# A change to a kernel

A Trainium2 kernel in raw Bass. Each change is traced through the code before it is run; then its result is given, and at the end why.

## The inputs

From the reference program:

~~~python
kernel_name = 'mk_audio_tower_d1_tok_aud1d256_r4_f6013a'
~~~

The reference program's inputs, by name, type and shape:

~~~text
x: float32 [16, 4000]
L0_attn_Wq: float32 [64, 512]
L0_attn_Wk: float32 [64, 512]
L0_attn_Wv: float32 [64, 512]
L0_attn_Wo: float32 [512, 64]
L0_ffn_sW1: float32 [64, 64]
L0_ffn_sb1: float32 [64]
L0_ffn_sW2: float32 [64, 128]
L0_ffn_sb2: float32 [128]
L0_ffn_sW3: float32 [128, 64]
L0_ffn_sb3: float32 [64]
L0_ffn_eW1: float32 [4, 64, 128]
L0_ffn_eb1: float32 [4, 128]
L0_ffn_eW2: float32 [4, 128, 64]
L0_ffn_eb2: float32 [4, 64]
L0_ffn_eW3: float32 [4, 64, 64]
L0_ffn_eb3: float32 [4, 64]
L0_ffn_gW: float32 [64, 4]
L0_ffn_gb: float32 [4]
~~~

## The kernel

This version passes the check below. Parts that the changes do not touch are left out, as marked.

~~~python
from contextlib import ExitStack
import numpy as np
import concourse.bass as bass
from concourse import mybir
ALU = mybir.AluOpType
ACT = mybir.ActivationFunctionType
F32 = mybir.dt.float32
F16 = mybir.dt.float16
I32 = mybir.dt.int32
AX_X = mybir.AxisListType.X
NB, NS = 16, 4000
UP, WIN = 4, 64
HOP = WIN // UP
NW = (UP * (NS - 1) + 1 - WIN) // WIN + 1
P = (NW + 1) // 2
TAP = 2 * HOP + 3
NBIN = WIN // 2 + 1
F, H, E = WIN, 8, 4
R = F // 2
NG = NB // 2
TB = 2 * P
TG = 2 * TB
QSCALE = 64.0
SCORE_SCALE = float(F) ** 0.5 / QSCALE
ALPHA, BETA = 0.12, 0.9
HEAD_BANK = (2, 3, 5, 6, 4, 7, 5, 4)
EPS = 1e-5
def columns(sizes):
    at, out = 0, {}
    for name, n in sizes:
        out[name] = (at, at + n)
        at += n
    return out, at
CF, NCF = columns([("interp", 128), ("ident", 128), ("dft", 128), ("fold4", 128), ("minus_low", 1)])
CH, NCH = columns([("ident", 128), ("spread", 4 * 128)])
WA, NWA = columns([("q", H * F), ("k", H * F), ("v", H * F), ("o", H * F)])
WF, NWF = columns([("w1", E * 128 + 128), ("gate", E), ("w2", E * F), ("w2s", 128), ("w3", 3 * F),
                   ("b1", E + 1), ("b2", 3), ("gb", E), ("b3", 2 * F)])
NV = 4 * E + 2
# ... lines 40 to 77 left out
def build(nc, x, cf_in, ch_in, wa_in, wf_in, out, y_dram):
    with ExitStack() as ctx:
        def sb(name, shape, dt=F32):
            return ctx.enter_context(nc.sbuf_tensor(name, shape, dt))
        def sem(name):
            return ctx.enter_context(nc.semaphore(name))
# ... lines 84 to 111 left out
        XT = sb("XT", [128, 3, TG], F16)
        YP = sb("YP", [128, 2, 2, 2, TG], F16)
        YS = sb("YS", [128, 3, H, TG], F16)
        probs = sb("probs", [P, 3, 4, TB])
        ZS = sb("ZS", [128, 2, 2, TG])
        AO = sb("AO", [128, TB])
# ... lines 118 to 127 left out
        b3s = sb("b3s", [2 * NV, 2 * F], F16)
        gt = sb("gt", [P, 5, NB, E])
        gs = sb("gs", [P, 8, NB])
        w16 = sb("w16", [P, NB, 2 * NV], F16)
        WT = sb("WT", [2 * NV, NB, P], F16)
        H2r = sb("H2r", [128, 2, 2, TG])
        FO = sb("FO", [128, 2, TB])
        res = sb("res", [P, 2, 2, 2, F])
        ps = ctx.enter_context(nc.psum_tensor("ps", [128, 8, 512], F32))
        def half_bank(n, rows, tiles):
            return ps[0:rows, n, :].bitcast(F16)[:, 0:tiles * 128].rearrange("p (t n) -> p t n", t=tiles)
# ... lines 139 to 149 left out
        xn_pool = sem("xn_pool")
        xs0_done, xs_pool, half_set, square_done, rstd_done = (
            sem(s) for s in ("xs0_done", "xs_pool", "half_set", "square_done", "rstd_done"))
        xt_mm, xt_cp, y_mm, y_hi, y_lo = (sem(s) for s in ("xt_mm", "xt_cp", "y_mm", "y_hi", "y_lo"))
        y_out = [sem(f"y_out{i}") for i in range(2)]
# ... lines 155 to 157 left out
        ao_mm, ao_cp, ta_mm, h2_done = (sem(s) for s in ("ao_mm", "ao_cp", "ta_mm", "h2_done"))
        mirrored, packed = sem("mirrored"), sem("packed")
        ln_dve, ln_pool, x2s_done, x2t_mm, x2t_cp = (sem(s) for s in ("ln_dve", "ln_pool", "x2s_done", "x2t_mm", "x2t_cp"))
        w1_split, gate_mm, gate_dve, gate_act, b3_hi = (
            sem(s) for s in ("w1_split", "gate_mm", "gate_dve", "gate_act", "b3_hi"))
# ... lines 163 to 167 left out
        block = ctx.enter_context(nc.Block())
        first, others, third, later = slice(0, 8), slice(8, 2 * NB), slice(8, 12), slice(12, 2 * NB)
        unit_of = [(bb, half) for bb in range(2) for half in range(2)]
        @block.sync
        def _(sp):
            for q in range(4):
                cols = slice(4 * q * P, 4 * (q + 1) * P)
                sp.wait_ge(pad_set, q + 1)
                sp.dma_start(tapsT[0:TAP, cols], x[:, cols]).then_inc(taps_in[q], 16)
            sp.dma_start(wf[:], wf_in).then_inc(ffn_w_in, 16)
            for g in range(1, NG):
                stage = y_dram[g % 3]
                for k in range(2):
                    for hl, ready in enumerate((y_hi, y_lo)):
                        sp.wait_ge(ready, 2 * g + k - 1)
                        if g >= 4 and k == 0 and hl == 0:
                            sp.wait_ge(y_in[g % 3], 32 * ((g - 1) // 3))
                        dst = bass.AP(stage.tensor, stage.offset + (hl * H + 4 * k) * TG,
                                      [[TG, 4], [2 * H * TG, R], [1, TG]])
                        sp.dma_start(dst, YP[:, g % 2, hl, k, :]).then_inc(y_out[g % 2], 16)
                sp.wait_ge(y_out[g % 2], 64 * ((g + 1) // 2))
                if g >= 3:
                    sp.wait_ge(s_mm, 8 * (g - 2))
                for hl in range(2):
                    src = bass.AP(stage.tensor, stage.offset + hl * H * TG,
                                  [[0, 2], [2 * H * TG, R], [1, H * TG]])
                    sp.dma_start(YS[64 * hl:64 * hl + 64, g % 3].rearrange("p h n -> p (h n)"), src,
                                 max_dma_last_dim=8192).then_inc(y_in[g % 3], 16)
            for g in range(NG):
                sp.wait_ge(res_done, g + 1)
                for bb in range(2):
                    b = 2 * g + bb
                    sp.dma_start(out[b, 0:NW - 1, :].rearrange("(p c) f -> p c f", c=2),
                                 res[0:P - 1, g % 2, bb]).then_inc(out_done[g % 2], 16)
                sp.dma_start(out[2 * g:2 * g + 2, NW - 1, :].rearrange("(a b) f -> a b f", a=1),
                             res[P - 1:P, g % 2, :, 0, :]).then_inc(out_done[g % 2], 16)
            for k in range(2):
                sp.wait_ge(out_done[k], 48 * (NG // 2))
        @block.tensor
        def _(pe):
            mm = nc.tensor.matmul
            def keep_warm(count):
                for _ in range(count):
                    mm(ps[:, 0, :], warm[:, 0:128], warm[:], start=True, stop=True)
# ... lines 212 to 250 left out
            def x_transpose(g):
# ... lines 252 to 260 left out
                if g >= 5:
                    pe.wait_ge(x2t_cp, g - 4)
                xt = half_bank(7, 128, 4)
                for i in range(4):
                    t = nc.tensor.transpose(xt[:, i, 0:P], xs[:, 4 * g + i, :], ident16[0:P, 0:P])
                t.then_inc(xt_mm, 1)
            def y_project(g, k):
                pe.wait_ge(xt_cp, g + 1)
                if g == 1 and k == 0:
                    pe.wait_ge(packed, 1)
                    pe.wait_ge(yd_lo, 4)
                else:
                    pe.wait_ge(y_lo, 2 * g + k - 2)
                mm(ps[:, 6, 0:TG], scoreP[:, 4 * k:4 * k + 4, :].rearrange("p h f -> p (h f)"), XT[:, g % 3, :],
                   start=True, stop=True).then_inc(y_mm, 1)
            def y_direct(h):
                if h == 0:
                    pe.wait_ge(xt_cp, 1)
                    pe.wait_ge(wprod_cp, 4)
                if h == 5:
                    pe.wait_ge(xt_cp, 2)
                if h >= 6:
                    pe.wait_ge(yd_lo, 3 if h == 6 else 5)
                mm(ps[:, HEAD_BANK[h], 0:TG], scoreW[:, h].rearrange("p r f -> p (r f)"), XT[:, 0, :],
                   start=True, stop=True).then_inc(yd_mm, 1)
            def scores(n):
                g, t = divmod(n, 8)
                (bb, half), cj = unit_of[t // 2], t % 2
                if g > 0 and t == 0:
                    pe.wait_ge(y_in[g % 3], 32 * ((g - 1) // 3 + 1))
                if n >= 2:
# ... lines 292 to 300 left out
            def mix(n):
# ... lines 302 to 305 left out
                pe.wait_ge(s_act, n + 1)
                if cj == 0 and 4 * g + u >= 2:
                    pe.wait_ge(z_cp, 4 * g + u - 1)
                if n == 0:
                    pe.wait_ge(yd_lo, H)
                for hh in range(4):
                    last = mm(ps[R * hh:R * hh + R, 4 + half, bb * TB:(bb + 1) * TB],
                              xn[0:keys, 4 * g + 2 * bb + cj, :], probs[0:keys, n % 3, hh, :],
                              start=(cj == 0), stop=(cj == 1))
                last.then_inc(z_mm, 1)
            def attn_out(g):
                pe.wait_ge(z_cp, 4 * g + 4)
                for c in range(2):
                    for half in range(2):
                        z = ZS[:, g % 2, half, :].rearrange("p (b c n) -> p b c n", b=2, c=2)[:, :, c, :]
                        last = mm(ps[F * c:F * c + F, 7, 0:TB].rearrange("p (b n) -> p b n", b=2),
                                  outW[:, half, :], z, start=(half == 0), stop=(half == 1))
                last.then_inc(ao_mm, 1)
            def attn_out_T(g):
                pe.wait_ge(ao_cp, g + 1)
                for bb in range(2):
                    last = nc.tensor.transpose(ps[0:P, 7, bb * 128:(bb + 1) * 128], AO[:, bb * P:(bb + 1) * P], ident)
                last.then_inc(ta_mm, 1)
            def x2_transpose(g):
                pe.wait_ge(x2s_done, g + 1)
                pe.wait_ge(h2_done, min(g + 2, NG))
                xt = half_bank(7, 128, 4)
                for i in range(4):
                    last = nc.tensor.transpose(xt[:, i, 0:P], x2s[:, g % 2, i, :], ident16[0:P, 0:P])
                last.then_inc(x2t_mm, 1)
            def gates(r):
                bank = 6 + r
                if r == 0:
                    pe.wait_ge(w1_split, 2)
                    pe.wait_ge(y_lo, 2 * NG - 2)
                pe.wait_ge(x2t_cp, 4 * r + 4)
                G0 = E * 128 + 128
                for i in range(NB):
                    row = NB * r + i
                    for k, w in enumerate((w1h, w1l)):
                        last = mm(ps[0:P, bank, i * E:(i + 1) * E], X2T[:, row // 4, (row % 4) * P:(row % 4 + 1) * P],
                                  w[:, G0:G0 + E], start=(k == 0), stop=(k == 1))
                last.then_inc(gate_mm, 1)
            def routing_T(r):
                pe.wait_ge(route_done, r + 1)
                wt = half_bank(6 + r, 2 * NV, 8)
                for b in range(8):
                    last = nc.tensor.transpose(wt[:, b, 0:P], w16[:, 8 * r + b, :], ident16[0:P, 0:P])
                last.then_inc(wt_mm, 1)
            pe.wait_ge(act1, 6)
# ... lines 356 to 360 left out
            for n in range(8 * NG):
# ... lines 362 to 374 left out
                if n in (7, 8):
                    y_project(2, n - 7)
                if t == (3 if g == 1 else 0) and 1 <= g < NG - 2:
                    x_transpose(g + 2)
                if t == (4 if g == 1 else 1) and 1 <= g < NG - 2:
                    y_project(g + 2, 0)
                if t == (5 if g == 1 else 3) and 1 <= g < NG - 2:
                    y_project(g + 2, 1)
                if t == (4 if g == 1 else 2) and g >= 1:
                    if g + 2 < NG:
                        pe.wait_ge(xt_cp, g + 3)
                    else:
                        pe.wait_ge(x2t_cp, g - 2)
                    attn_out(g - 1)
                if t == (7 if g == 1 else 4) and g >= 1:
                    attn_out_T(g - 1)
                if t == 6 and g >= 2:
                    x2_transpose(g - 2)
                if n == 8 * (NG - 2) + 1:
                    gates(0)
            for n in (8 * NG - 2, 8 * NG - 1):
                mix(n)
            def layer1(g, e):
                n = (E + 1) * g + e
                if n >= 3:
                    pg, pu = divmod(n - 3, E + 1)
                    if pu < 3:
                        pe.wait_ge(l1_act, 3 * pg + pu + 1)
                    else:
                        pe.wait_ge(l1_dve, 2 * pg + pu - 2)
                for k, w in enumerate((w1h, w1l)):
                    last = mm(ps[:, n % 3, 0:TG], w[:, e * 128:(e + 1) * 128], X2T[:, g, :],
                              start=(k == 0), stop=(k == 1))
                last.then_inc(l1_mm, 1)
            def layer2(g, k):
                n = 3 * g + k
                if n >= 2:
                    pe.wait_ge(l2_act, n - 1)
                if k < 2:
                    pe.wait_ge(l1_act, 3 * g + (2, 3)[k])
                    if k == 1:
                        pe.wait_ge(l1_dve, 2 * g + 1)
                    for j in range(2):
                        e = 2 * k + j
                        last = mm(ps[F * j:F * j + F, 3 + n % 2, 0:TG],
                                  wf[:, WF["w2"][0] + e * F:WF["w2"][0] + (e + 1) * F], H1[:, g % 2, e, :],
                                  start=True, stop=True)
                else:
                    pe.wait_ge(l1_dve, 2 * g + 2)
                    last = mm(ps[:, 3 + n % 2, 0:TG], wf[:, slice(*WF["w2s"])], H1[:, g % 2, E, :],
                              start=True, stop=True)
                last.then_inc(l2_mm, 1)
            def spread(g, k):
                m = 2 * g + k
                if g % 4 == 0 and k == 0:
                    pe.wait_ge(wt_cp, g // 4 + 1)
                if m >= 1:
                    pe.wait_ge(mix_done, m)
                for c in range(2):
                    at = CH["spread"][0] + (2 * k + c) * 128
                    o = ps[:, 5, 0:TG].rearrange("p (b c n) -> p b c n", b=2, c=2)[:, :, c, :]
                    last = mm(o, ch[0:2 * NV, at:at + 128], WT[:, 2 * g:2 * g + 2, :], start=True, stop=True)
                last.then_inc(wb_mm, 1)
            def layer3(g):
                pe.wait_ge(mix_done, 2 * g + 2)
                pe.wait_ge(l2_act, 3 * g + 3)
                if g >= 1:
                    pe.wait_ge(res_done, g)
                for c in range(2):
                    o = ps[F * c:F * c + F, 6, 0:TB].rearrange("p (b n) -> p b n", b=2)
                    mm(o, b3s[:, c * F:(c + 1) * F], WT[:, 2 * g:2 * g + 2, :], start=True, stop=False)
                for k in range(3):
                    for c in range(2):
                        o = ps[F * c:F * c + F, 6, 0:TB].rearrange("p (b n) -> p b n", b=2)
                        r = H2[:, g % 2, k, :].rearrange("p (b c n) -> p b c n", b=2, c=2)[:, :, c, :]
                        last = mm(o, wf[:, WF["w3"][0] + k * F:WF["w3"][0] + (k + 1) * F], r,
                                  start=False, stop=(k == 2))
                last.then_inc(l3_mm, 1)
            def result_T(g):
                pe.wait_ge(fo_cp, g + 1)
                for bb in range(2):
                    last = nc.tensor.transpose(ps[0:P, 6, bb * 128:(bb + 1) * 128],
                                               FO[:, g % 2, bb * P:(bb + 1) * P], ident)
                last.then_inc(to_mm, 1)
            pe.wait_ge(w1_split, 3)
            pe.wait_ge(s_act, 8 * NG)
            for e in range(3):
                layer1(0, e)
            pe.wait_ge(x2t_cp, NG - 2)
            attn_out(NG - 1)
            for e in range(3, E + 1):
                layer1(0, e)
            routing_T(0)
            for g in range(NG + 2):
                if g < NG:
                    layer2(g, 0)
                    if g == 4:
                        routing_T(1)
                    spread(g, 0)
                if g == 0:
                    attn_out_T(NG - 1)
                if g + 1 < NG:
                    layer1(g + 1, 0)
                if g < NG:
                    layer2(g, 1)
                if g + 1 < NG:
                    layer1(g + 1, 1)
                if g < NG:
                    spread(g, 1)
                if g >= 2:
                    result_T(g - 2)
                if g + 1 < NG:
                    layer1(g + 1, 2)
                if g < NG:
                    layer2(g, 2)
                if g == 0:
                    x2_transpose(NG - 2)
                if g == 1:
                    x2_transpose(NG - 1)
                    gates(1)
                if g + 1 < NG:
                    layer1(g + 1, 3)
                if 1 <= g <= NG:
                    layer3(g - 1)
                if g + 1 < NG:
                    layer1(g + 1, 4)
        def parts(rows):
            n = rows.stop - rows.start
            xr = xs[:, rows, :].rearrange("p t (k a r) -> p t k a r", k=2, a=2)
            return xr[:, :, :, 0, :], xr[:, :, :, 1, :], xn[:, rows, :].unsqueeze(2).broadcast_to([P, n, 2, R])
        dve1_at = {}
        gate_at = {}
        class Steps:
            def __init__(self, eng, s):
                self.eng, self.s, self.n = eng, s, 0
            def done(self, ins):
                ins.then_inc(self.s, 1)
                self.n += 1
                return self.n
            def wait(self, n=None):
                self.eng.wait_ge(self.s, self.n if n is None else n)
        @block.vector
        def _(dve):
            v = nc.vector
            for q in range(4):
                v.memset(tapsT[:, 4 * q * P:4 * (q + 1) * P], 0.0).then_inc(pad_set, 1)
            r = 0.5 ** 0.5
            for q in range(3):
                cols = slice(4 * q * P, 4 * (q + 1) * P)
                dve.wait_ge(gsq_done, q + 1)
                v.tensor_scalar(poly[:, cols], ps[:, 4 + q, 0:4 * P], 1.3, r, ALU.add, ALU.mult).then_inc(poly_dve, 1)
                dve.wait_ge(poly_dve, 2 * q + 1)
                v.tensor_tensor(poly[:, cols], poly[:, cols], poly[:, cols], ALU.mult).then_inc(poly_dve, 1)
            dve.wait_ge(poly_act, 1)
            dve.wait_ge(gauss_done, 4)
            v.tensor_tensor(poly[:, 12 * P:], poly[:, 12 * P:], gauss[:, 12 * P:], ALU.add).then_inc(sum_dve, 1)
            st = Steps(dve, dve1)
            halves = (slice(0, NB), slice(NB, 2 * NB))
            def wide(row, rows, n, of=stat):
                return of[:, row, rows].unsqueeze(2).broadcast_to([P, rows.stop - rows.start, n])
            for i, rows in enumerate(halves):
                dve.wait_ge(sq_done, 2 * i + 2)
                dve1_at["power", rows.start] = st.done(
                    v.tensor_tensor(spec2[:, rows, 1:NBIN - 1], spec2[:, rows, 1:NBIN - 1],
                                    spec2[:, rows, NBIN:F], ALU.add))
            for i, rows in enumerate((first, others)):
                dve.wait_ge(act1, i + 1)
                dve1_at["peak", rows.start] = st.done(
                    v.tensor_reduce(stat[:, 0, rows], mag[:, rows, :], AX_X, ALU.max))
                if rows == first:
                    st.wait()
                    dve1_at["over"] = st.done(
                        v.scalar_tensor_tensor(masked[:, rows, :], wide(0, rows, NBIN), -ALPHA, mag[:, rows, :],
                                               ALU.mult, ALU.add))
            def mask(rows):
                st.wait(st.done(v.tensor_tensor(masked[:, rows, :], masked[:, rows, :], mag[:, rows, :], ALU.mult)))
                dve1_at["dist", rows.start] = st.done(
                    v.scalar_tensor_tensor(dist[:, rows, :], wide(0, rows, NBIN), -BETA, masked[:, rows, :],
                                           ALU.mult, ALU.add))
            def clip(rows):
                st.done(v.scalar_tensor_tensor(masked[:, rows, :], wide(0, rows, NBIN), BETA, masked[:, rows, :],
                                               ALU.mult, ALU.min))
            dve.wait_ge(act1, 3)
# ... lines 558 to 561 left out
            def soft_minimum(rows):
                st.wait(st.done(v.tensor_tensor(tok[:, rows, 0:NBIN], masked[:, rows, :], dist[:, rows, :], ALU.add)))
                dve1_at["token", rows.start] = st.n
            def total(rows, of):
                st.done(v.tensor_tensor(norm[:, 1, rows], of[:, rows, 0], of[:, rows, R], ALU.add))
                st.wait(st.done(v.tensor_reduce(norm[:, 0, rows], of[:, rows, 0:NBIN], AX_X, ALU.add)))
                st.wait(st.done(v.scalar_tensor_tensor(norm[:, 2, rows], norm[:, 0, rows], 2.0, norm[:, 1, rows],
                                                       ALU.mult, ALU.subtract)))
            def centre(rows):
                dve1_at["centred", rows.start] = st.done(
                    v.scalar_tensor_tensor(mag[:, rows, :], wide(2, rows, NBIN, norm), -1.0 / F,
                                           tok[:, rows, 0:NBIN], ALU.mult, ALU.add))
            def variance(rows):
                total(rows, masked)
                dve1_at["variance", rows.start] = st.done(
                    v.tensor_scalar(norm[:, 3, rows], norm[:, 2, rows], 1.0 / F, EPS, ALU.mult, ALU.add))
            st.wait()
            dve.wait_ge(act1, 6)
            soft_minimum(first)
            total(first, tok)
            centre(first)
            st.wait()
            st.wait(st.done(v.tensor_tensor(masked[:, first, :], mag[:, first, :], mag[:, first, :], ALU.mult)))
            variance(first)
            dve.wait_ge(act1, 7)
            mask(others)
            rows = slice(0, 4)
            dve.wait_ge(rstd_done, 1)
            st.wait(st.done(v.tensor_tensor(xn[:, rows, :], mag[:, rows, 0:R], wide(4, rows, R, norm), ALU.mult)))
            high, low, twice = parts(rows)
            st.wait(st.done(v.tensor_copy(high, twice)))
            v.tensor_tensor(low, twice, high, ALU.subtract).then_inc(xs0_done, 1)
            dve.wait_ge(wprod_cp, 2)
            for k in range(2):
                v.scalar_tensor_tensor(scoreW[F:128, 4 * k:4 * k + 4].rearrange("p h r f -> p (h r f)"),
                                       ps[F:128, 4 + k, :], QSCALE,
                                       scoreW[F:128, 4 * k:4 * k + 4].rearrange("p h r f -> p (h r f)"),
                                       ALU.mult, ALU.subtract).then_inc(wprod_cp, 1)
            def x_take(g):
                dve.wait_ge(xt_mm, g + 1)
                if g >= 3:
                    dve.wait_ge(s_mm, 8 * (g - 2))
                v.tensor_copy(XT[:, g % 3, :].rearrange("p (t n) -> p t n", t=4),
                              half_bank(7, 128, 4)[:, :, 0:P]).then_inc(xt_cp, 1)
            def y_take(g, k):
                m = 2 * g + k - 2
                dve.wait_ge(y_mm, m + 1)
                if g >= 3:
                    dve.wait_ge(y_out[g % 2], 64 * ((g - 1) // 2))
                v.tensor_copy(YP[:, g % 2, 0, k, :], ps[:, 6, 0:TG]).then_inc(y_hi, 1)
                dve.wait_ge(y_hi, m + 1)
                v.tensor_tensor(YP[:, g % 2, 1, k, :], ps[:, 6, 0:TG], YP[:, g % 2, 0, k, :],
                                ALU.subtract).then_inc(y_lo, 1)
            def z_take(g, u):
                bb, half = unit_of[u]
                dve.wait_ge(z_mm, 8 * g + 2 * u + 2)
                if g >= 2:
                    dve.wait_ge(ao_mm, g - 1)
                v.tensor_copy(ZS[:, g % 2, half, bb * TB:(bb + 1) * TB],
                              ps[:, 4 + half, bb * TB:(bb + 1) * TB]).then_inc(z_cp, 1)
            def ao_take(g):
                dve.wait_ge(ao_mm, g + 1)
                if g >= 1:
                    dve.wait_ge(ta_mm, g)
                v.tensor_copy(AO[:], ps[:, 7, 0:TB]).then_inc(ao_cp, 1)
            def add_attention(g):
                rows = slice(4 * g, 4 * g + 4)
                dve.wait_ge(ta_mm, g + 1)
                dve.wait_ge(mirrored, 2)
                v.scalar_tensor_tensor(h2[:, rows, :], ps[0:P, 7, 0:4 * F].rearrange("p (t f) -> p t f", f=F), 0.0,
                                       tok[:, rows, :], ALU.max, ALU.add).then_inc(h2_done, 1)
            def centre2(g):
                rows = slice(4 * g, 4 * g + 4)
                dve.wait_ge(h2_done, g + 1)
                v.tensor_reduce(lnst[:, 0, :], h2[:, rows, :], AX_X, ALU.add).then_inc(ln_dve, 1)
                dve.wait_ge(ln_dve, 3 * g + 1)
                if g >= 1:
                    dve.wait_ge(x2s_done, g)
                v.scalar_tensor_tensor(ln[:], lnst[:, 0, :].unsqueeze(2).broadcast_to([P, 4, F]), -1.0 / F,
                                       h2[:, rows, :], ALU.mult, ALU.add).then_inc(ln_dve, 1)
            def squares2(g):
                dve.wait_ge(ln_pool, 5 * g + 1)
                v.tensor_reduce(lnst[:, 2, :], lnsq[:], AX_X, ALU.add).then_inc(ln_dve, 1)
            def x2_take(g):
                dve.wait_ge(x2t_mm, g + 1)
                v.tensor_copy(X2T[:, g, :].rearrange("p (t n) -> p t n", t=4),
                              half_bank(7, 128, 4)[:, :, 0:P]).then_inc(x2t_cp, 1)
            gst = Steps(dve, gate_dve)
            def step(ins):
                gst.wait(gst.done(ins))
            def per_token(row):
                return gs[:, row].unsqueeze(2).broadcast_to([P, NB, E])
            def gate_logits(r):
                if r:
                    dve.wait_ge(wt_mm, r)
                dve.wait_ge(gate_mm, r + 1)
                gb = wf[0:P, slice(*WF["gb"])].unsqueeze(1).broadcast_to([P, NB, E])
                step(v.tensor_tensor(gt[:, 0], ps[0:P, 6 + r, 0:NB * E].rearrange("p (t e) -> p t e", e=E), gb,
                                     ALU.add))
                step(v.tensor_reduce(gs[:, 0], gt[:, 0], AX_X, ALU.max))
                gst.done(v.tensor_tensor(gt[:, 0], gt[:, 0], per_token(0), ALU.subtract))
                gate_at["logits", r] = gst.n
            def gate_softmax(r):
                dve.wait_ge(gate_act, 4 * r + 2)
                step(v.reciprocal(gt[:, 2], gt[:, 2]))
                step(v.tensor_tensor(gt[:, 1], gt[:, 1], gt[:, 2], ALU.mult))
                step(v.tensor_reduce(gs[:, 1], gt[:, 1], AX_X, ALU.add))
                step(v.reciprocal(gs[:, 2], gs[:, 1]))
                gst.done(v.tensor_tensor(gt[:, 1], gt[:, 1], per_token(2), ALU.mult))
            def gate_wins(r):
                gst.wait()
                for e in range(E):
                    gst.done(v.memset(gt[:, 0, :, e], float(e)))
                for d in range(1, E):
                    gst.done(v.tensor_tensor(gt[:, 1 + d, :, 0:E - d], gt[:, 1, :, 0:E - d], gt[:, 1, :, d:E], ALU.is_ge))
                gst.wait()
                for d in range(1, E):
                    step(v.tensor_tensor(gt[:, 0, :, 0:E - d], gt[:, 0, :, 0:E - d], gt[:, 1 + d, :, 0:E - d], ALU.add))
                    gst.done(v.tensor_tensor(gt[:, 0, :, d:E], gt[:, 0, :, d:E], gt[:, 1 + d, :, 0:E - d],
                                             ALU.subtract))
                    if d < E - 1:
                        gst.wait()
            def gate_gap(r):
                gst.wait()
                gst.done(v.tensor_scalar(gt[:, 2], gt[:, 0], float(E - 1), None, ALU.is_equal))
                step(v.tensor_scalar(gt[:, 3], gt[:, 0], float(E - 2), None, ALU.is_equal))
                step(v.tensor_tensor(gt[:, 4], gt[:, 2], gt[:, 3], ALU.subtract))
                step(v.tensor_tensor(gt[:, 4], gt[:, 4], gt[:, 1], ALU.mult))
                gst.done(v.tensor_reduce(gs[:, 4], gt[:, 4], AX_X, ALU.add))
                gate_at["gap", r] = gst.n
            def gate_rows(r):
                dve.wait_ge(gate_act, 4 * r + 4)
                gst.done(v.tensor_tensor(gt[:, 2], gt[:, 2], per_token(5), ALU.mult))
                step(v.tensor_tensor(gt[:, 3], gt[:, 3], per_token(6), ALU.mult))
                step(v.tensor_tensor(gt[:, 0], gt[:, 2], gt[:, 3], ALU.add))
                wv = w16[:, 8 * r:8 * r + 8, :].rearrange("p b (c v) -> p (b c) v", c=2)
                for k in (0, 2 * E):
                    gst.done(v.tensor_copy(wv[:, :, k:k + E], gt[:, 0]))
                step(v.memset(wv[:, :, 4 * E:NV], 1.0))
                gst.done(v.tensor_tensor(wv[:, :, E:2 * E], gt[:, 0], wv[:, :, 0:E], ALU.subtract))
                v.tensor_tensor(wv[:, :, 3 * E:4 * E], gt[:, 0], wv[:, :, 0:E], ALU.subtract).then_inc(route_done, 1)
            def routing_take(r):
                dve.wait_ge(wt_mm, r + 1)
                v.tensor_copy(WT[:, 8 * r:8 * r + 8, :], half_bank(6 + r, 2 * NV, 8)[:, :, 0:P]).then_inc(wt_cp, 1)
            x_take(0)
            for h in range(H):
                dve.wait_ge(yd_hi, h + 1)
                v.tensor_tensor(YS[F:128, 0, h, :], ps[F:128, HEAD_BANK[h], 0:TG], YS[F:128, 0, h, :],
                                ALU.subtract).then_inc(yd_lo, 1)
                if h == 3:
                    x_take(1)
                if h == 4:
                    y_take(1, 0)
            y_take(1, 1)
            clip(others)
            st.wait()
            dve.wait_ge(act1, 10)
            soft_minimum(third)
            total(third, tok)
            centre(third)
            st.wait()
            st.wait(st.done(v.tensor_tensor(masked[:, third, :], mag[:, third, :], mag[:, third, :], ALU.mult)))
            variance(third)
            z_take(0, 0)
            soft_minimum(later)
            total(later, tok)
            z_take(0, 1)
            centre(later)
            z_take(0, 2)
            x_take(2)
            y_take(2, 0)
            y_take(2, 1)
            z_take(0, 3)
            dve.wait_ge(square_done, 1)
            variance(later)
            z_take(1, 0)
            x_take(3)
            y_take(3, 0)
            ao_take(0)
            z_take(1, 1)
            for g in range(1, NG):
                if g == 1:
                    y_take(3, 1)
                    z_take(1, 2)
                    add_attention(0)
                    centre2(0)
                    continue
                if g + 2 < NG:
                    x_take(g + 2)
                z_take(g - 1, 3)
                if g == 2:
                    squares2(0)
                if g + 2 < NG:
                    y_take(g + 2, 0)
                ao_take(g - 1)
                z_take(g, 0)
                if g + 2 < NG:
                    y_take(g + 2, 1)
                if g == NG - 2:
                    gate_logits(0)
                z_take(g, 1)
                if g == NG - 1:
                    gate_gap(0)
                add_attention(g - 1)
                centre2(g - 1)
                if g == NG - 2:
                    gate_softmax(0)
                z_take(g, 2)
                squares2(g - 1)
                if g == NG - 2:
                    gate_wins(0)
                if g == NG - 1:
                    gate_rows(0)
                if g >= 2:
                    x2_take(g - 2)
            z_take(NG - 1, 3)
            def relu1(g, e):
                n = (E + 1) * g + e
                dve.wait_ge(l1_mm, n + 1)
                if g >= 2:
                    dve.wait_ge(l2_mm, 3 * (g - 1))
                v.tensor_scalar(H1[:, g % 2, e, :], ps[:, n % 3, 0:TG], wf[:, WF["b1"][0] + e:WF["b1"][0] + e + 1],
                                0.0, ALU.add, ALU.max).then_inc(l1_dve, 1)
            def weigh(g, k):
                dve.wait_ge(l2_act, 3 * g + k + 1)
                dve.wait_ge(wb_mm, 2 * g + k + 1)
                if g >= 2:
                    dve.wait_ge(l3_mm, g - 1)
                v.tensor_tensor(H2[:, g % 2, k, :], H2r[:, g % 2, k, :], ps[:, 5, 0:TG], ALU.mult).then_inc(mix_done, 1)
            def fo_take(g):
                dve.wait_ge(l3_mm, g + 1)
                if g >= 2:
                    dve.wait_ge(to_mm, g - 1)
                v.tensor_copy(FO[:, g % 2, :], ps[:, 6, 0:TB]).then_inc(fo_cp, 1)
            def finish(g):
                dve.wait_ge(to_mm, g + 1)
                if g >= 2:
                    dve.wait_ge(out_done[g % 2], 48 * (g // 2))
                v.tensor_tensor(res[:, g % 2].rearrange("p b c f -> p (b c) f"),
                                ps[0:P, 6, 0:4 * F].rearrange("p (t f) -> p t f", f=F),
                                h2[:, 4 * g:4 * g + 4, :], ALU.add).then_inc(res_done, 1)
            ao_take(NG - 1)
            for e in range(3, E + 1):
                relu1(0, e)
            routing_take(0)
            for g in range(NG + 2):
                if g == 2:
                    gate_logits(1)
                if g == 3:
                    gate_gap(1)
                if g < NG:
                    weigh(g, 0)
                if g == 0:
                    add_attention(NG - 1)
                    centre2(NG - 1)
                if g < NG:
                    weigh(g, 1)
                if g == 0:
                    squares2(NG - 1)
                    x2_take(NG - 2)
                if g >= 2:
                    finish(g - 2)
                if g == 1:
                    x2_take(NG - 1)
                if g == 2:
                    gate_softmax(1)
                if g + 1 < NG:
                    relu1(g + 1, 3)
                if 1 <= g <= NG:
                    fo_take(g - 1)
                if g + 1 < NG:
                    relu1(g + 1, 4)
                if g == 2:
                    gate_wins(1)
                if g == 3:
                    gate_rows(1)
                    routing_take(1)
        @block.scalar
        def _(act):
            n_interp = CF["interp"][1]
            act.dma_start(cf[:, 0:n_interp], cf_in[:, 0:n_interp]).then_inc(interp_in, 16)
            act.dma_start(cf[:, n_interp:], cf_in[:, n_interp:]).then_inc(const_in, 16)
            act.dma_start(wa[:], wa_in).then_inc(attn_w_in, 16)
            act.dma_start(ch[:], ch_in).then_inc(const16_in, 16)
            fn = nc.scalar.activation
            r = 0.5 ** 0.5
            def gauss_square(q):
                act.wait_ge(interp_mm, q + 1)
                fn(gauss[:, 4 * q * P:4 * (q + 1) * P], ps[:, 4 + q, 0:4 * P], ACT.Square, bias=-0.7).then_inc(gsq_done, 1)
            def gauss_exp(q):
                cols = slice(4 * q * P, 4 * (q + 1) * P)
                act.wait_ge(gsq_done, q + 1)
                fn(gauss[:, cols], gauss[:, cols], ACT.Exp, bias=float(np.log(0.5)), scale=-0.5).then_inc(gauss_done, 1)
            gauss_square(0)
            for q in range(1, 4):
                gauss_square(q)
                gauss_exp(q - 1)
            fn(poly[:, 12 * P:], ps[:, 7, 0:4 * P], ACT.Square, bias=1.3 * r, scale=r).then_inc(poly_act, 1)
            gauss_exp(3)
# ... lines 861 to 868 left out
            def distance_terms(rows, n):
                act.wait_ge(dve1, dve1_at["dist", rows.start])
                fn(dist[:, rows, :], dist[:, rows, :], ACT.Abs).then_inc(act1, 1)
                act.wait_ge(act1, n + 1)
                fn(dist[:, rows, :], dist[:, rows, :], ACT.Sigmoid).then_inc(act1, 1)
            def distance_log(rows, n):
                act.wait_ge(act1, n + 2)
                fn(dist[:, rows, :], dist[:, rows, :], ACT.Ln).then_inc(act1, 1)
# ... lines 877 to 890 left out
            def head_high(h):
                act.wait_ge(yd_mm, h + 1)
                fn(YS[:, 0, h, :], ps[:, HEAD_BANK[h], 0:TG], ACT.Copy).then_inc(yd_hi, 1)
            for h in range(5):
                head_high(h)
            def gate_sigmoids(r):
                act.wait_ge(gate_dve, gate_at["logits", r])
                fn(gt[:, 1], gt[:, 0], ACT.Sigmoid).then_inc(gate_act, 1)
                fn(gt[:, 2], gt[:, 0], ACT.Sigmoid, scale=-1.0).then_inc(gate_act, 1)
            def gap_sigmoids(r):
                act.wait_ge(gate_dve, gate_at["gap", r])
                fn(gs[:, 5], gs[:, 4], ACT.Sigmoid).then_inc(gate_act, 1)
                fn(gs[:, 6], gs[:, 4], ACT.Sigmoid, scale=-1.0).then_inc(gate_act, 1)
            for n in range(8 * NG):
                act.wait_ge(s_mm, n + 1)
                if n >= 3:
                    act.wait_ge(z_mm, n - 2)
                fn(probs[:, n % 3].rearrange("p (j h) n -> p j (h n)", j=2), ps[0:P, 2 * (n % 2):2 * (n % 2) + 2, 0:TG],
                   ACT.Sigmoid, scale=SCORE_SCALE).then_inc(s_act, 1)
                if n == 0:
                    for h in range(5, H):
                        head_high(h)
                if n == 1:
                    distance_log(others, 7)
                if n == 7:
                    act.wait_ge(dve1, dve1_at["centred", later.start])
                    fn(masked[:, later, :], mag[:, later, :], ACT.Square).then_inc(square_done, 1)
                if n == 8 * (NG - 2) + 4:
                    gate_sigmoids(0)
                if n == 8 * (NG - 1) + 5:
                    gap_sigmoids(0)
            def relu1(g, e):
                n = (E + 1) * g + e
                act.wait_ge(l1_mm, n + 1)
                if g >= 2:
                    act.wait_ge(l2_mm, 3 * (g - 1))
                fn(H1[:, g % 2, e, :], ps[:, n % 3, 0:TG], ACT.Relu,
                   bias=wf[:, WF["b1"][0] + e:WF["b1"][0] + e + 1]).then_inc(l1_act, 1)
            def relu2(g, k):
                n = 3 * g + k
                act.wait_ge(l2_mm, n + 1)
                if g >= 2:
                    act.wait_ge(l3_mm, g - 1)
                dst = H2r[:, g % 2, k, :] if k < 2 else H2[:, g % 2, 2, :]
                fn(dst, ps[:, 3 + n % 2, 0:TG], ACT.Relu,
                   bias=wf[:, WF["b2"][0] + k:WF["b2"][0] + k + 1]).then_inc(l2_act, 1)
            for e in range(3):
                relu1(0, e)
            for g in range(NG):
                for k in range(3):
                    relu2(g, k)
                    if g + 1 < NG:
                        relu1(g + 1, k)
                    if g == 2 and k == 0:
                        gate_sigmoids(1)
                    if g == 3 and k == 1:
                        gap_sigmoids(1)
        @block.gpsimd
        def _(pool):
            v = nc.gpsimd
            v.memset(warm[:], 0.0).then_inc(warm_set, 1)
            v.memset(half_neg[:], -0.5).then_inc(half_set, 1)
            v.memset(idle[:], 0.0).then_inc(idle_set, 1)
            for q in range(3):
                cols = slice(4 * q * P, 4 * (q + 1) * P)
                pool.wait_ge(poly_dve, 2 * q + 2)
                pool.wait_ge(gauss_done, q + 1)
                v.tensor_tensor(poly[:, cols], poly[:, cols], gauss[:, cols], ALU.add).then_inc(sum_pool, 1)
            def wide(row, rows, n, of=stat):
                return of[:, row, rows].unsqueeze(2).broadcast_to([P, rows.stop - rows.start, n])
            pool.wait_ge(dve1, dve1_at["peak", others.start])
            v.tensor_scalar(stat[:, 1, others], stat[:, 0, others], -ALPHA, None, ALU.mult).then_inc(level_pool, 1)
            pool.wait_ge(level_pool, 1)
            v.tensor_tensor(masked[:, others, :], wide(1, others, NBIN), mag[:, others, :], ALU.add).then_inc(over_pool, 1)
            pool.wait_ge(ffn_w_in, 16)
            v.tensor_copy(w1h[:], wf[:, 0:E * 128 + 128 + E]).then_inc(w1_split, 1)
            pool.wait_ge(w1_split, 1)
            v.tensor_tensor(w1l[:], wf[:, 0:E * 128 + 128 + E], w1h[:], ALU.subtract).then_inc(w1_split, 1)
            pool.wait_ge(half_set, 1)
            def inverse_deviation(rows, of):
                pool.wait_ge(dve1, dve1_at["variance", of.start])
                v.tensor_tensor(norm[:, 4, rows], norm[:, 3, rows], half_neg[0:P, rows],
                                ALU.pow).then_inc(rstd_done, 1)
            def split_rows(g):
                rows = slice(4 * g, 4 * g + 4)
                pool.wait_ge(rstd_done, min(g, 4))
                v.tensor_tensor(xn[:, rows, :], mag[:, rows, 0:R],
                                norm[:, 4, rows].unsqueeze(2).broadcast_to([P, 4, R]), ALU.mult).then_inc(xn_pool, 1)
                high, low, twice = parts(rows)
                pool.wait_ge(xn_pool, 2 * g - 1)
                v.tensor_copy(high, twice).then_inc(xn_pool, 1)
                pool.wait_ge(xn_pool, 2 * g)
                v.tensor_tensor(low, twice, high, ALU.subtract).then_inc(xs_pool, 1)
            def norm2(g):
                pool.wait_ge(ln_dve, 3 * g + 2)
                v.tensor_tensor(lnsq[:], ln[:], ln[:], ALU.mult).then_inc(ln_pool, 1)
                pool.wait_ge(ln_dve, 3 * g + 3)
                v.tensor_scalar(lnst[:, 3, :], lnst[:, 2, :], 1.0 / F, EPS, ALU.mult, ALU.add).then_inc(ln_pool, 1)
                pool.wait_ge(ln_pool, 5 * g + 2)
                v.tensor_tensor(lnst[:, 4, :], lnst[:, 3, :], half_neg[0:P, 0:4], ALU.pow).then_inc(ln_pool, 1)
# ... lines 991 to 998 left out
                v.tensor_tensor(x2s[:, g % 2, :, F:2 * F], x2[:], x2s[:, g % 2, :, 0:F],
                                ALU.subtract).then_inc(x2s_done, 1)
            inverse_deviation(first, first)
            split_rows(1)
# ... lines 1003 to 1008 left out
            pool.wait_ge(b3_hi, 2)
            v.tensor_tensor(b3s[:], b3h[:], b3, ALU.add).then_inc(w1_split, 1)
            inverse_deviation(third, third)
            split_rows(2)
            inverse_deviation(slice(12, 16), later)
            split_rows(3)
            inverse_deviation(slice(16, 2 * NB), later)
            for rows in (slice(0, 12), later):
                pool.wait_ge(dve1, dve1_at["token", later.start if rows == later else third.start])
                v.tensor_copy(tok[:, rows, NBIN:F], tok[:, rows, NBIN - 2:0:-1]).then_inc(mirrored, 1)
            for g in range(1, NG):
# ... lines 1020 to 1023 left out
def stacked(*blocks):
    return np.concatenate([a for a, n in blocks for _ in range(n)], axis=0)
def kernel(**inputs):
# ... lines 1027 to 1034 left out
    def put(name, at, rows, block):
        c0 = WF[name][0] + at
        wf[rows:rows + block.shape[0], c0:c0 + block.shape[1]] = block
# ... lines 1038 to 1061 left out
    aps = [nc.dram_tensor(n, v.shape, mybir.dt.from_np(v.dtype), kind="ExternalInput").ap() for n, v in arrays.items()]
    out = nc.dram_tensor("tower_out", (NB, NW, F), F32, kind="ExternalOutput").ap()
    y_stage = [nc.dram_tensor(f"y_stage{i}", (R, 2, H, TG), F16, kind="Internal").ap() for i in range(3)]
# ... lines 1065 to 1068 left out
~~~

## The check

Each version is built for the chip and then run in the instruction-level simulator with its race detector on. The run must end, and the outputs must be finite and agree with the reference within bounds. A version can fail by a data race, a semaphore race, a deadlock, NaN or inf, wrong values, a read of memory that it has not written, or a refusal by the build. The simulator fills memory that was never written with NaN and refuses most reads of bytes that still belong to an earlier tile. The race detector takes semaphore waits and drains, with what follows from them, as order. Queue order serves between TensorE's matmuls and transposes, except in the row-tile case below; on another engine it does not order a compute instruction's write after an earlier compute instruction's read, whatever the distance. It also counts as data races, when nothing orders them, two engines on one PSUM bank and 32-partition quadrant, reads included; two matmuls from different row tiles of one tiling mode into one bank and quadrant; and two Pool instructions in which different Q7 cores both read or both write the same 16 partitions, the cores being counted from each operand's start partition. A wait on an engine's compute instruction covers its earlier compute instructions. Most reads of SBUF or PSUM bytes last written under another tensor's name are refused, padding included.

## Change 1, to the kernel above

~~~diff
--- before.py
+++ after.py
@@ -466,10 +466,10 @@
                 layer1(0, e)
             routing_T(0)
             for g in range(NG + 2):
+                if g == 1:
+                    x2_transpose(NG - 1)
                 if g < NG:
                     layer2(g, 0)
-                    if g == 4:
-                        routing_T(1)
                     spread(g, 0)
                 if g == 0:
                     attn_out_T(NG - 1)
@@ -490,7 +490,6 @@
                 if g == 0:
                     x2_transpose(NG - 2)
                 if g == 1:
-                    x2_transpose(NG - 1)
                     gates(1)
                 if g + 1 < NG:
                     layer1(g + 1, 3)
@@ -498,6 +497,8 @@
                     layer3(g - 1)
                 if g + 1 < NG:
                     layer1(g + 1, 4)
+                if g == 3:
+                    routing_T(1)
         def parts(rows):
             n = rows.stop - rows.start
             xr = xs[:, rows, :].rearrange("p t (k a r) -> p t k a r", k=2, a=2)
@@ -665,22 +666,26 @@
                 dve.wait_ge(gate_act, 4 * r + 2)
                 step(v.reciprocal(gt[:, 2], gt[:, 2]))
                 step(v.tensor_tensor(gt[:, 1], gt[:, 1], gt[:, 2], ALU.mult))
-                step(v.tensor_reduce(gs[:, 1], gt[:, 1], AX_X, ALU.add))
+                gst.done(v.tensor_reduce(gs[:, 1], gt[:, 1], AX_X, ALU.add))
+            def gate_scale(r):
+                gst.wait()
                 step(v.reciprocal(gs[:, 2], gs[:, 1]))
                 gst.done(v.tensor_tensor(gt[:, 1], gt[:, 1], per_token(2), ALU.mult))
-            def gate_wins(r):
+            def count_wins(d):
+                gst.wait()
+                gst.done(v.tensor_tensor(gt[:, 0, :, 0:E - d], gt[:, 0, :, 0:E - d], gt[:, 1 + d, :, 0:E - d], ALU.add))
+                gst.wait()
+                gst.done(v.tensor_tensor(gt[:, 0, :, d:E], gt[:, 0, :, d:E], gt[:, 1 + d, :, 0:E - d], ALU.subtract))
+            def gate_wins_near(r):
                 gst.wait()
                 for e in range(E):
                     gst.done(v.memset(gt[:, 0, :, e], float(e)))
                 for d in range(1, E):
                     gst.done(v.tensor_tensor(gt[:, 1 + d, :, 0:E - d], gt[:, 1, :, 0:E - d], gt[:, 1, :, d:E], ALU.is_ge))
-                gst.wait()
-                for d in range(1, E):
-                    step(v.tensor_tensor(gt[:, 0, :, 0:E - d], gt[:, 0, :, 0:E - d], gt[:, 1 + d, :, 0:E - d], ALU.add))
-                    gst.done(v.tensor_tensor(gt[:, 0, :, d:E], gt[:, 0, :, d:E], gt[:, 1 + d, :, 0:E - d],
-                                             ALU.subtract))
-                    if d < E - 1:
-                        gst.wait()
+                count_wins(1)
+            def gate_wins_far(r):
+                for d in range(2, E):
+                    count_wins(d)
             def gate_gap(r):
                 gst.wait()
                 gst.done(v.tensor_scalar(gt[:, 2], gt[:, 0], float(E - 1), None, ALU.is_equal))
@@ -725,15 +730,15 @@
             z_take(0, 0)
             soft_minimum(later)
             total(later, tok)
+            centre(later)
             z_take(0, 1)
-            centre(later)
+            dve.wait_ge(square_done, 1)
+            variance(later)
             z_take(0, 2)
             x_take(2)
             y_take(2, 0)
             y_take(2, 1)
             z_take(0, 3)
-            dve.wait_ge(square_done, 1)
-            variance(later)
             z_take(1, 0)
             x_take(3)
             y_take(3, 0)
@@ -759,21 +764,21 @@
                     y_take(g + 2, 1)
                 if g == NG - 2:
                     gate_logits(0)
-                z_take(g, 1)
+                if g == NG - 1:
+                    gate_wins_near(0)
+                    gate_wins_far(0)
+                add_attention(g - 1)
+                centre2(g - 1)
                 if g == NG - 1:
                     gate_gap(0)
-                add_attention(g - 1)
-                centre2(g - 1)
+                z_take(g, 1)
+                squares2(g - 1)
                 if g == NG - 2:
                     gate_softmax(0)
+                    gate_scale(0)
                 z_take(g, 2)
-                squares2(g - 1)
-                if g == NG - 2:
-                    gate_wins(0)
-                if g == NG - 1:
-                    gate_rows(0)
-                if g >= 2:
-                    x2_take(g - 2)
+                x2_take(g - 2)
+            gate_rows(0)
             z_take(NG - 1, 3)
             def relu1(g, e):
                 n = (E + 1) * g + e
@@ -805,36 +810,41 @@
                 relu1(0, e)
             routing_take(0)
             for g in range(NG + 2):
-                if g == 2:
-                    gate_logits(1)
-                if g == 3:
-                    gate_gap(1)
                 if g < NG:
                     weigh(g, 0)
                 if g == 0:
                     add_attention(NG - 1)
                     centre2(NG - 1)
+                if g == 1:
+                    x2_take(NG - 1)
+                if g == 2:
+                    gate_softmax(1)
+                if g == 3:
+                    gate_wins_far(1)
                 if g < NG:
                     weigh(g, 1)
                 if g == 0:
                     squares2(NG - 1)
                     x2_take(NG - 2)
+                if g == 2:
+                    gate_scale(1)
+                if g == 3:
+                    gate_gap(1)
                 if g >= 2:
                     finish(g - 2)
-                if g == 1:
-                    x2_take(NG - 1)
-                if g == 2:
-                    gate_softmax(1)
                 if g + 1 < NG:
                     relu1(g + 1, 3)
+                if g == 2:
+                    gate_wins_near(1)
                 if 1 <= g <= NG:
                     fo_take(g - 1)
+                if g == 1:
+                    gate_logits(1)
+                if g == 3:
+                    gate_rows(1)
                 if g + 1 < NG:
                     relu1(g + 1, 4)
-                if g == 2:
-                    gate_wins(1)
                 if g == 3:
-                    gate_rows(1)
                     routing_take(1)
         @block.scalar
         def _(act):
@@ -912,12 +922,12 @@
                         head_high(h)
                 if n == 1:
                     distance_log(others, 7)
-                if n == 7:
+                if n == 4:
                     act.wait_ge(dve1, dve1_at["centred", later.start])
                     fn(masked[:, later, :], mag[:, later, :], ACT.Square).then_inc(square_done, 1)
                 if n == 8 * (NG - 2) + 4:
                     gate_sigmoids(0)
-                if n == 8 * (NG - 1) + 5:
+                if n == 8 * (NG - 1) + 6:
                     gap_sigmoids(0)
             def relu1(g, e):
                 n = (E + 1) * g + e
@@ -941,7 +951,7 @@
                     relu2(g, k)
                     if g + 1 < NG:
                         relu1(g + 1, k)
-                    if g == 2 and k == 0:
+                    if g == 1 and k == 2:
                         gate_sigmoids(1)
                     if g == 3 and k == 1:
                         gap_sigmoids(1)
~~~

### Trace

1. The hunks in order.
 - PE tail: `x2_transpose(NG - 1)` moves from after `layer2(1, 2)` to the top of g == 1. It touches bank 7, x2s slot 1, and x2s_done, h2_done and x2t_mm.
 - PE tail: `routing_T(1)` moves from g == 4, before `spread(4, 0)`, to the end of g == 3. It touches bank 7, w16, route_done and wt_mm.
 - DVE gate helpers: softmax is split into `gate_softmax` and `gate_scale`, and wins into near and far with `count_wins`. They touch gt, gs and gate_dve.
 - DVE start: `centre(later)` and `variance(later)` move earlier among the z_takes. They touch mag, masked, norm, dve1 and square_done.
 - DVE main loop: gate steps, `add_attention`, `centre2`, `squares2` and `z_take(g, 1)` are reordered, and `gate_rows(0)` follows the loop.
 - DVE tail: `x2_take(NG - 1)` moves between `weigh(1, 0)` and `weigh(1, 1)`, and the gate steps of r = 1 move.
 - ACT: the Square moves from n == 7 to n == 4, `gap_sigmoids(0)` to n == 62, and `gate_sigmoids(1)` to g == 1, k == 2.

2. PE, `x2_transpose(7)`. It waits `pe.wait_ge(x2s_done, g + 1)`, which is 8, and `pe.wait_ge(h2_done, min(g + 2, NG))`, which is min(9, 8) = 8. It then writes `half_bank(7, 128, 4)`. The previous user of bank 7 is `x2_transpose(6)` in g == 0, read out by DVE in `x2_take(6)`: `dve.wait_ge(x2t_mm, g + 1)`, then the copy from `half_bank(7, 128, 4)` that raises x2t_cp to 7. Question: what orders that DVE read before the new PE write?

3. DVE order in g == 0 is weigh(0,0), add_attention(7), centre2(7), weigh(0,1), squares2(7), x2_take(6), relu1(1,3), relu1(1,4).
 - h2_done = 8 comes from add_attention(7), four instructions or more ahead of x2_take(6), so it does not cover it.
 - x2s_done = 8 comes from the end of Pool's norm2(7). Its printed waits on DVE are `ln_dve` at 3*7+2 = 23 (centre2(7)) and 3*7+3 = 24 (squares2(7)). squares2(7) stands just before x2_take(6), so this does not cover it either.

4. Earlier waits of PE in g == 0, after `x2_transpose(6)`.
 - layer1(1,3): n = 8, divmod(5, 5) = (1, 0), so it waits l1_act 4.
 - layer1(1,4): n = 9, divmod(6, 5) = (1, 1), so it waits l1_act 5.
 - ACT raises l1_act to 5 in relu1(1,1). ACT up to there waits only l1_mm and l2_mm, both raised by PE, so it carries nothing of x2_take(6).
 - Before that, layer2(0,2) waited l1_dve 2 (relu1(0,4)), and spread(0,1) waited mix_done 1. Both are ahead of x2_take(6) on DVE.

 No printed wait gives PE x2t_cp 7 or a later DVE value.

5. How the version before closed it: the call stood after `layer2(1, 2)`, whose `pe.wait_ge(l1_dve, 2 * g + 2)` is l1_dve 4, raised by relu1(1,4). That follows x2_take(6) on DVE, so a wait on it covers the read. The move to the top of g == 1 places the transposes before layer2(1,1) (l1_dve 3, relu1(1,3)) and before layer2(1,2). Both covering waits now come too late.

6. Does the same gap exist in the regular loop? `x2_transpose(g - 2)` at group g waits h2_done g, which is add_attention(g-1) in DVE iteration g. x2_take(g-3) closed iteration g-1, so it is covered. Only the last call, where the min clips 9 to 8, lacks this. `x2_transpose(6)` also waits 8, and add_attention(7) follows x2_take(5), so that one closes.

7. Left-out lines: part of norm2 and the Pool loop are not printed. The x2s slot that norm2(7) overwrites was last read by x2_transpose(5), so slot reuse calls for x2t_mm 6 and not for x2t_cp 7. Nothing printed shows Pool waiting for the DVE read of transpose 6. The PSUM page of the Trainium skill says that engines on one bank and quadrant must be kept apart by semaphores, since the hardware does not arbitrate.

8. Hang check for the tail, r = 1. DVE g == 1 does weigh(1,0), x2_take(7) (x2t_mm 8, issued before layer2(1,0)), weigh(1,1), relu1(2,3), fo_take(0), then gate_logits(1) with gate_mm 2. PE's gates(1) waits x2t_cp 8, already reached in DVE order. layer3(0) follows gates(1) and needs mix_done 2 and l2_act 3. ACT stops at gate_sigmoids(1) only after relu1(2,2). PE up to layer1(2,4) needs l1_act 8 at most, which is relu1(2,1). There is no cycle.

9. `routing_T(1)` at the end of PE g == 3 waits route_done 2. DVE's gate_rows(1) in g == 3 follows fo_take(2), whose l3_mm 3 comes from layer3(2), earlier on PE. relu1(4,4) and routing_take(1) follow. gap_sigmoids(1) on ACT comes after relu1(4,1), and gate_gap(1) needs only weigh(3,1). Its bank 7 was read by gate_logits(1), which route_done 2 covers. This closes.

10. Gate helpers: `count_wins(1)` begins with `gst.wait()`, after all the memsets and compares. Each add and subtract is separated by a wait, and gate_gap begins with one. In r = 0, `gate_wins_near(0)` overwrites gt[:, 0] after gate_softmax waited gate_act 2, so ACT's reads are done. The same holds in r = 1 with gate_act 6. This closes.

11. ACT Square at n == 4 waits dve1 for centre(later). On DVE that stands after z_take(0,0), needing z_mm 2, that is s_act 2. soft_minimum(later) has read masked before it. variance(later) waits square_done and then precedes z_take(0,2), which needs z_mm 6 from probabilities after the Square. There is no cycle.

12. `gap_sigmoids(0)` at n == 62: gate_gap(0) stands after add_attention(6) (ta_mm 7, attn_out_T(6) at n = 60) and before z_take(7,1). mix(60) needs z_cp 29 from z_take(7,0), which is earlier. gate_rows(0) waits gate_act 4 after z_take(7,2), whose z_mm 62 needs s_act 62. This closes.

13. Weighing: the one open access is the PE write of bank 7 by x2_transpose(7) against the DVE read of bank 7 by x2_take(6), on the same partitions. In time the read probably lands first, since Pool still has to finish norm2(7). The detector, however, takes only waits and drains, with what follows from them, as order, and none connects the pair. The forecast is a data race in PSUM, with the values themselves likely unharmed; a hidden Pool wait on x2t_cp is the only way out.

Verdict before the run: it fails with a data race (chance of passing: 7 in 100).

### Result

The version failed with a data race.

~~~text
PsumBankConflict: PSUM bank conflict (core 0): PE WRITE(ps) and the earlier DVE READ(ps) both use PSUM bank 7, partitions 0-31, and nothing orders them: the earlier instruction is DVE instruction #219 and engine PE is only synchronized with DVE instructions through #218.
Prior Instruction I-2009 : DVE TensorCopy wait:S[x2t_mm]>=7 out=[dt.float16@X2T_set+3000:[[4000, 128], [1, 500]]] in=[dt.float16@ps_set+7168:[[8192, 128], [128, 4], [1, 125]]]  update:S[x2t_cp]++1
Current Instruction I-1155 :  PE Matmult wait:S[h2_done]>=8 out=[dt.float16@ps_set+7168:[[8192, 128], [1, 125]]] in=[dt.float16@ch_set:[[640, 125], [1, 125]], dt.float16@x2s_set+512:[[1024, 125], [1, 128]]] start_tensor_calc=True stop_tensor_calc=True is_transpose=True tile_size=(128, 128) tile_position=(0, 0) 
~~~

## Trying a fix

Step 2 asks for the missing order and step 5 names the move at fault. In the message, DVE #219 is `x2_take(6)` reading bank 7, and I-1155 is the first transpose of `x2_transpose(7)`; its `h2_done` 8 is raised before that read. PE needs `x2t_cp` 7.

~~~diff
--- before.py
+++ after.py
@@ -468,4 +468,5 @@
             for g in range(NG + 2):
                 if g == 1:
+                    pe.wait_ge(x2t_cp, NG - 1)
                     x2_transpose(NG - 1)
                 if g < NG:
~~~

The wait for `x2t_cp` 7 puts the DVE copy in `x2_take(6)` before the first write of bank 7, and the early place stays. DVE reaches that copy from PE work of g == 0 alone, namely `spread(0, 1)` and `x2_transpose(6)`, so no cycle arises. The eighth increment follows `x2t_mm` 8, after the wait. The remaining risk is a second fault hidden in the reordered gate steps or in left-out lines. Chance of passing: 88 in 100.

The patched version passed the check.

The pass confirms that the wait closes the race and that the reordered gate steps hid no second one; the patched version was not run on a chip. It cures the fault with the one order that was missing, and PE gives up only starting ahead of the copy. By the printed waits, the call placed after `layer2(1, 1)` would serve too, at the price of part of the move; that was not run.

"PE work of g == 0 alone, namely `spread(0, 1)` and `x2_transpose(6)`" is false: `add_attention(NG - 1)` also needs `attn_out_T(NG - 1)`, and `squares2(NG - 1)` needs Pool. The pass shows that no cycle arises all the same.

## Why change 1 failed

A PSUM bank may be written again, in the 32-partition quadrants that another engine has read, only where semaphores order that read first, directly or through other engines. The Trainium skill's PSUM page requires this, and so does the detector, which also takes drains as order. Before the change, `layer2(1, 1)` and `layer2(1, 2)` stood ahead of the call, and their waits on `l1_dve` carried that order unnamed. A run on a chip could be harmed: the page says that overlapping accesses are not arbitrated and that colliding reads mostly return wrong data.

The trace in hindsight. Steps 3, 4 and 5 decided it, and they hold, the words "waits only l1_mm and l2_mm" in step 4 for ACT's tail alone. ACT's earlier waits on `dve1` and `gate_dve` name values raised before `x2_take(6)`, so the conclusion stands. The count in step 3, "four instructions or more ahead of x2_take(6)", holds by the code: between the two, `centre2` gives two instructions and `weigh(0, 1)` and `squares2` one each. The message's `#218` fits `squares2(7)`, the instruction just before the read, which `x2s_done` 8 covers.

Step 7 left open what Pool's unprinted lines wait for, and step 13 called a hidden wait there "the only way out"; the message settles that no such wait reached PE. The expectation in step 13 that the read probably lands first was not tested on a chip. The hang and order checks in steps 8 to 12 agree with the pass of the patched version.

To carry over. When a PSUM writer is moved earlier on its queue, list the waits it used to stand behind, and check that those it still has, with what follows from them, cover the last access of that bank and quadrant by another engine.
